# A change to a kernel

A Trainium2 kernel in raw Bass. Each change is traced through the code before it is run; then its result is given, and at the end why.

## The inputs

From the reference program:

~~~python
kernel_name = 'mk_flamingo_gated_d1_seqx_r8_16f9f3'
~~~

The reference program's inputs, by name, type and shape:

~~~text
x: float32 [8, 128, 512]
ctx_4096: float32 [8, 128, 512]
mask_BxSxS2_bk0: bool [8, 128, 128]
g_xattn: float32 [1]
g_ffn: float32 [1]
L0_xattn_position_bias: float32 [32, 128, 128]
L0_xattn_ln_weight: float32 [512]
L0_xattn_w_q: float32 [4096, 512]
L0_xattn_w_k: float32 [4096, 512]
L0_xattn_w_v: float32 [4096, 512]
L0_xattn_w_out: float32 [512, 4096]
L0_ffn_weight: float32 [512, 512]
L0_ffn_weight_scale: float32 [1]
L0_ffn_bias: float32 [512]
~~~

## The kernel

This version passes the check below. Parts that the changes do not touch are left out, as marked.

~~~python
from contextlib import ExitStack
import concourse.bass as bass
from concourse import mybir
ALU = mybir.AluOpType
ACT = mybir.ActivationFunctionType
F32 = mybir.dt.float32
F32R = mybir.dt.float32r
BF16 = mybir.dt.bfloat16
U8 = mybir.dt.uint8
P = 128
BANKS = 8
EPS = 1e-5
# ... lines 13 to 16 left out
class Part:
    def __init__(self, steps, first_step, first_split):
# ... lines 19 to 21 left out
        self.index = {step: n for n, step in enumerate(steps)}
        self.splits = [sum(s[0] not in UNSPLIT for s in steps[:n + 1]) for n in range(len(steps))]
    def bank(self, step):
        return (self.first_step + self.index[step]) % BANKS
    def done(self, step, i=0):
        return self.first_step + self.index[step] + 1 + i * len(self.steps)
    def split(self, step, i=0):
        return self.first_split + self.splits[self.index[step]] + i * self.splits[-1]
    def fillable(self, step, *operands, i=0):
        n = max([self.index[step] - BANKS + 1] + [self.index[s] + 1 for s in operands])
        return max(self.first_step + n, 0) + i * len(self.steps)
def flamingo_layer(nc, x, ctx_rows, mask, g_xattn, g_ffn, pos_bias, ln_weight, w_q, w_k, w_v, w_out,
                   w_ffn, w_ffn_scale, ffn_bias, out):
    B, L, D = x.shape
    HD = w_q.shape[0]
    H = HD // P
    C = D // P
    PAIRS = H // 2
    LOOPS = PAIRS - 2
    HB = B // 2
    assert L == P and D == 4 * P and HB * P == 512
# ... lines 43 to 57 stand in the diff
        ("V", j) for j in range(B // 2)]
    PROJECTIONS = ([("Q", 0, 0), ("Q", 0, 1)] + quarters("A", 0) + quarters("S", 0)
                   + [("Q", 1, 0), ("Q", 1, 1)] + quarters("A", 1)
                   + quarters("S", 1) + [("V", j) for j in range(B // 2)])
    BODY = PROJECTIONS + [("O", b) for b in range(B)]
    TAIL = [("LO", b) for b in range(6)] + [("YT", 0), ("LO", 6), ("LO", 7)]
    for b in range(1, B):
        TAIL += [("YT", b), ("F", b - 1)]
    TAIL += [("F", B - 1)]
    EPILOGUE = (PROJECTIONS[:12] + [("TF", j) for j in range(C)] + PROJECTIONS[12:]
# ... lines 68 to 73 left out
    assert len(ENTRY) % BANKS == 0 and len(BODY) % BANKS == 0 and len(BODY_UNITS) % 2 == 0
# ... lines 75 to 84 left out
    with ExitStack() as stack:
        def sb(name, shape, dtype):
            return stack.enter_context(nc.sbuf_tensor(name, shape, dtype))
        def sem(name):
            return stack.enter_context(nc.semaphore(name))
        banks = [stack.enter_context(nc.psum_tensor(f"bank{k}", [P, 512], F32)) for k in range(BANKS)]
# ... lines 91 to 93 left out
        ctxT = halves("ctxT", [P, C, B * P])
        wqT = halves("wqT", [P, C, P])
        wvT = halves("wvT", [P, C, 2 * P])
        def layout(*tensors):
            with ExitStack() as scope:
                return [scope.enter_context(nc.sbuf_tensor(*tensor)) for tensor in tensors]
        ctx_area, t_rows, tT_whole, kw_whole, _, kw_sets, kw_sums, _, xT_f32, _, staged, gathered = layout(
            ("ctx_area", [P, B, D], F32), ("t_rows", [P, HB, 4, 2 * P], F32),
            ("tT", [P, 2, 4, 2, 512], F32R), ("kw", [P, 2, 7, 2, P], F32R), ("kw_pad", [P, 512], F32),
            ("kw_sets", [P, 2, 5, 2, P], F32), ("kw_sums", [P, 3, 2, P], F32), ("sum_pad2", [P, 256], F32),
            ("xT_f32", [P, 2, D], F32), ("kept_pad", [P, 1024], F32),
            ("staged", [P, 4, 512], F32), ("gathered", [P, 4, 512], F32))
        xT_whole, attnT_whole, v_whole, pT_whole, woT_whole, qT_whole, attn_sum, attn_part, kT, scores_area = layout(
            ("xT", [P, 2, C, B * P], F32R), ("attnT", [P, 2, 2, B * P], F32R), ("v", [P, 2, B, 2 * P], F32R),
# ... lines 108 to 114 left out
        xT, attnT, v, pT, woT, qT, tT, kw = [
# ... lines 116 to 128 left out
        weight_f32 = sb("weight_f32", [P, 2, C, P], F32)
# ... lines 130 to 155 left out
        std = sb("std", [P, B], F32)
        rstd = sb("rstd", [P, B], F32)
        sqrt_dummy = sb("sqrt_dummy", [P, 1], F32)
        hvar = sb("hvar", [P, B], F32)
        rms = sb("rms", [P, B], F32)
        rrms = sb("rrms", [P, B], F32)
        shift = sb("shift", [P, B], F32)
        neg_mean = sb("neg_mean", [P, B], F32)
        bank_full = sem("bank_full")
# ... lines 165 to 183 stand in the diff
        u4_made = sem("u4_made")
        key_blocks = ("C11", "C12", "C21", "C22")
        block_ready = {name: sem(f"ready_{name}") for name in key_blocks}
        block_stored = {name: sem(f"stored_{name}") for name in key_blocks}
        keys_landed = [sem(f"keys_landed{s}") for s in range(2)]
        k_hi_ready = sem("k_hi_ready")
        k_ready = sem("k_ready")
        bounds_set = sem("bounds_set")
        ctx_landed = [sem(f"ctx_landed{b}") for b in range(B)]
# ... lines 193 to 253 left out
        def target(part, step):
            kind, n = step[0], step[1]
            bank = banks[part.bank(step)][:, :]
            four = bank.rearrange("p (c n) -> p c n", c=C)
            if kind == "TF":
                return [t[:, :, n * P:(n + 1) * P] for t in wfT] + [four]
            if kind == "PT":
                return [t[:, n * HB:(n + 1) * HB, :] for t in pT] + [four]
            if kind == "V":
                return [t[:, 2 * n:2 * n + 2, :] for t in v] + [bank.rearrange("p (b n) -> p b n", b=2)]
            assert kind == "Q"
            half = step[2]
# ... lines 266 to 272 stand in the diff
            rows_at = slice(b * P, (b + 1) * P)
            if kind == "TT":
                return [t[:, 2 * turn[2]:2 * turn[2] + 2, :, rows_at].rearrange("p t c n -> p (t c) n")
                        for t in tT] + [bank]
            return [t[:, :, rows_at] for t in ctxT] + [bank]
        def x_target(b):
            return [xT_f32[:, b % 2, :].rearrange("p (c n) -> p c n", c=C)] + [
                t[:, :, b * P:(b + 1) * P] for t in xT]
        def key_weights(name, u):
            whole = ("A11", "A12", "A21", "A22", "S4")
            if name in whole:
                return kw_sets[:, u % 2, whole.index(name), :, :]
            return kw_sums[:, ("S3", "S2", "S1").index(name), :, :]
# ... lines 286 to 291 stand in the diff
                flat, at = kw_sums[:, 0:1, :, :], slice(4, 5)
            else:
# ... lines 294 to 300 stand in the diff
        def weight_unit(units, unit):
            kind, s, _ = unit
            flat = weight_f32[:, (units.first_step + units.index[unit]) % 2, :, :]
            if kind in ("TO", "TP"):
                return raw_o[:, s, :].rearrange("p (c n) -> p c n", n=P), flat, *[
                    t[:, s, :].rearrange("p (c n) -> p c n", n=P) for t in (woT if kind == "TO" else woT_of_last)]
            if kind == "TV":
                return raw_v[:, :, s * P:(s + 1) * P], flat, *[t[:, :, s * P:(s + 1) * P] for t in wvT]
            return raw_q[:, :, s * P:(s + 1) * P], flat, *wqT
        def y_target(b):
            return [t[:, :, b * P:(b + 1) * P] for t in ctxT] + [
                banks[tail.bank(("YT", b))][:, :].rearrange("p (c n) -> p c n", c=C)]
        def blocks(part, step):
            bank = banks[part.bank(step)][:, :].rearrange("p (b t n) -> p b t n", b=2, t=2)
# ... lines 315 to 319 left out
        def pT_halves(half):
            return [pT_f32[:, half, :].rearrange("p (b n) -> p b n", b=HB)] + [
                t[:, half * HB:(half + 1) * HB, :] for t in pT]
        block = stack.enter_context(nc.Block())
        @block.sync
        def _(sp):
# ... lines 326 to 328 left out
            def load_q(pair):
                load_blocks(raw_q.rearrange("p c (k a) -> p c k a", a=32), lambda g: wq_blocks[pair, g], wq_landed)
            def load_k(pair):
                load_blocks(raw_k.rearrange("p c (k a) -> p c k a", a=32), lambda g: wk_blocks[pair, g], wk_landed)
            def load_v(pair):
                load_blocks(raw_v.rearrange("p c (k a) -> p c k a", a=32), lambda g: wv_blocks[pair, g], wv_landed)
            def load_o(pair):
                for s in range(2):
                    load_blocks(raw_o[:, s, :].rearrange("p (k a) -> p k a", a=32),
                                lambda g: wo_blocks[pair, g, :, s], wo_landed)
            def load_ctx(b):
                sp.dma_start(ctx_tile[b], ctx_rows[b]).then_inc(ctx_landed[b], 16)
            def load_keys(pair, s):
                sp.dma_start(kept_area[:, s, 1, :], keys[2 * pair + s]).then_inc(keys_landed[s], 16)
# ... lines 343 to 347 left out
                if b >= 2:
                    sp.wait_ge(xT_split, b - 1)
                for j in range(4):
                    sp.dma_start(xT_f32[32 * j:32 * (j + 1), b % 2, :].rearrange("p (c i q) -> p c i q", i=4, q=32),
                                 blocked_x[b].rearrange("(i p) (c j q) -> j p c i q", p=32, j=4, q=32)[j]
                                 ).then_inc(xT_landed[b % 2], 16)
            def store_block(name, u):
                s, half = int(name[1]) - 1, int(name[2]) - 1
                sp.wait_ge(block_ready[name], u + 1)
# ... lines 357 to 367 stand in the diff
                sp.dma_start(acc[:, 2 * j:2 * j + 2, :],
                             x[2 * j:2 * j + 2].rearrange("b p d -> p b d")).then_inc(x_landed[j], 16)
            sp.wait_ge(kw_turned, 4)
            load_k(2)
            sp.dma_start(ln_row, ln_weight.partition_broadcast(P)).then_inc(ln_landed, 16)
            sp.dma_start(mask_u8[:, :, :], mask.rearrange("b q k -> q b k")).then_inc(mask_landed, 16)
            sp.dma_start(pos[:, :, :], pos_pairs[0]).then_inc(pos_landed, 16)
# ... lines 375 to 381 stand in the diff
                    store_x_blocks(u - 5)
                if u + 3 < UNITS:
                    sp.wait_ge(kw_turned, 2 * (u + 3))
                    load_k(u + 3)
                store_block("C21", u)
                if 6 <= u < 6 + B:
                    load_xT(u - 6)
                store_block("C12", u)
                if u == 3:
                    load_q(0)
                    load_v(0)
                if u == UNITS - 6:
                    for name in key_blocks:
                        sp.wait_ge(block_stored[name], 16)
                    load_keys(0, 0)
                if u == UNITS - 2:
                    sp.wait_ge(kw_turned, 2 * UNITS)
# ... lines 399 to 401 left out
            for name in key_blocks:
                sp.wait_ge(block_stored[name], 16 * UNITS)
            load_keys(0, 1)
            def load_pos(pair):
                sp.wait_ge(bias_ready, 2 * pair)
                sp.dma_start(pos[:, :, :], pos_pairs[pair]).then_inc(pos_landed, 16)
            def transpose_blocks(pair, s):
                head = 2 * pair + s
# ... lines 410 to 449 left out
            sp.wait_ge(bank_full, epi.done(("TF", C - 1)))
# ... lines 451 to 462 left out
        def _(pool):
# ... lines 464 to 477 left out
            def normalize_probs(head, halves=(0, 1)):
                for half in halves:
                    pool.wait_ge(recips_ready, 2 * head + half + 1)
                    part = probs[:, half * HB:(half + 1) * HB, :]
                    factor = recips[:, half * HB:(half + 1) * HB].unsqueeze(2).to_broadcast([P, HB, P])
                    nc.gpsimd.tensor_tensor(part, part, factor, ALU.mult).then_inc(probs_ready, 1)
            def weight_lo(units, unit, i=0):
                _, flat, hi, lo = weight_unit(units, unit)
                pool.wait_ge(w_hi_ready, units.done(unit, i))
                nc.gpsimd.tensor_tensor(lo, flat, hi.bitcast(F32), ALU.subtract).then_inc(w_ready, 1)
# ... lines 488 to 497 left out
            def t_rows_of(b):
                near, far = ctx_tile[b], ctx_tile[b + HB]
                pool.wait_ge(ctx_landed[b], 16)
                pool.wait_ge(ctx_landed[b + HB], 16)
                half = D // 2
                for at, one, other, made in ((1, far[:, 0:half], near[:, 0:half], 0),
                                             (2, far[:, half:D], far[:, 0:half], 0),
                                             (0, far[:, half:D], t_rows[:, b, 1, :], 1),
                                             (3, near[:, half:D], t_rows[:, b, 0, :], 3)):
                    if made:
                        pool.wait_ge(t_rows_made[b], made)
                    nc.gpsimd.tensor_tensor(t_rows[:, b, at, :], one, other,
                                            ALU.subtract).then_inc(t_rows_made[b], 1)
            def sum_key_weights(name, u):
                one, other, op = {"S1": ("A21", "A22", ALU.add), "S2": ("S1", "A11", ALU.subtract),
# ... lines 513 to 543 stand in the diff
                    for group in ("A1", "S21", "S3"):
                        key_weights_lo(group, u + 1)
                if u == UNITS - 2:
                    weight_lo(entry_units, ("TQ", 0, 0))
                if u == UNITS - 1:
# ... lines 549 to 555 stand in the diff
            keys_lo_of(1, 0)
            add_bias_and_mask(1, 16, entry.done(("S", 0, 3)))
            normalize_probs(0)
            keys_lo_of(0, 1)
            weight_lo(entry_units, ("TQ", 0, 1))
            add_bias_and_mask(0, 32, entry.done(("S", 1, 3)))
            normalize_probs(1)
            transposed_probs_lo(0, 0)
            transposed_probs_lo(0, 1)
# ... lines 565 to 627 left out
        def _(act):
# ... lines 629 to 631 left out
            def split_hi(part, step, i=0):
                hi, _, bank = target(part, step)
                act.wait_ge(bank_full, part.done(step, i))
                nc.scalar.activation(hi, bank, ACT.Copy).then_inc(hi_ready, 1)
            def weight_hi(units, unit, last_use=None, i=0):
                _, flat, hi, _ = weight_unit(units, unit)
# ... lines 638 to 640 left out
                nc.scalar.activation(hi, flat, ACT.Copy).then_inc(w_hi_ready, 1)
            def attention_part(part, step, i=0):
# ... lines 643 to 646 left out
                nc.scalar.activation(attn_part[:, j % 2, :, :], blocks(part, step)[1],
                                     ACT.Copy).then_inc(attn_part_ready, 1)
            def attention_hi(part, step, i=0):
                act.wait_ge(evacuated, part.done(step, i))
                nc.scalar.activation(attn_slot(step)[0], attn_sum[:, step[2], :, :],
                                     ACT.Copy).then_inc(attn_hi_ready, 1)
# ... lines 653 to 665 left out
            def transposed_probs_hi(head, half, last_read):
# ... lines 667 to 670 left out
                nc.scalar.activation(hi, whole, ACT.Copy).then_inc(pT_hi_ready, 1)
            def exps(head, halves=(0, 1)):
                for half in halves:
                    act.wait_ge(max_ready, 2 * head + half + 1)
                    for b in range(half * HB, (half + 1) * HB):
# ... lines 676 to 680 left out
                nc.scalar.activation(acc[:, b, :], acc[:, b, :], ACT.Identity,
                                     scale=rstd[:, b:b + 1], bias=shift[:, b:b + 1]).then_inc(x_normalized, 1)
            def turn_hi(turn):
                hi, _, bank = turn_target(turn)
                act.wait_ge(turned, turn_index[turn] + 1)
                nc.scalar.activation(hi, bank, ACT.Copy).then_inc(turned_hi, 1)
            def xT_hi(b):
                whole, hi, _ = x_target(b)
                act.wait_ge(xT_landed[b % 2], 64 * (b // 2) + 64)
# ... lines 690 to 718 stand in the diff
                    act.wait_ge(var_ready, 1)
                    nc.scalar.activation(std[:, :], var_eps[:, :], ACT.Sqrt).then_inc(std_ready, 1)
                if u == 4:
                    act.wait_ge(var_ready, 2)
# ... lines 723 to 728 stand in the diff
                    key_weights_hi("S3", u + 1)
                    key_weights_hi("A22S4", u + 1)
                if 7 <= u < 7 + B:
                    xT_hi(u - 7)
                if u == UNITS - 3:
                    act.wait_ge(gates_landed, 32)
                    nc.scalar.activation(tanhs[:, :], gates[:, :], ACT.Tanh).then_inc(tanh_ready, 1)
                    weight_hi(entry_units, ("TQ", 0, 0))
                if u == UNITS - 2:
                    weight_hi(entry_units, ("TV", 0, 0))
                if u == UNITS - 1:
# ... lines 740 to 800 left out
            for j in range(C):
                hi, _, bank = target(epi, ("TF", j))
                act.wait_ge(bank_full, epi.done(("TF", j)))
                nc.scalar.activation(hi, bank, ACT.Copy, scale=scale_col[:, 0:1]).then_inc(hi_ready, 1)
# ... lines 805 to 816 left out
            def gate_acc(b):
                act.wait_ge(evacuated, epi.done(("O", b)))
                nc.scalar.activation(acc[:, b, :], acc[:, b, :], ACT.Copy,
# ... lines 820 to 827 left out
            def tail_std(b):
# ... lines 829 to 831 left out
                nc.scalar.activation(neg_mean[:, b:b + 1], mean_var[:, b, 0:1], ACT.Copy,
                                     scale=-1.0).then_inc(mean_negated, 1)
            def tail_rows(b):
                act.wait_ge(norm_ready, b + 1)
                act.wait_ge(mean_negated, b + 1)
                nc.scalar.activation(shift[:, b:b + 1], neg_mean[:, b:b + 1], ACT.Copy,
# ... lines 838 to 843 left out
            def split_y_hi(b):
                hi, _, bank = y_target(b)
                act.wait_ge(bank_full, tail.done(("YT", b)))
                nc.scalar.activation(hi, bank, ACT.Copy).then_inc(y_hi_ready, 1)
# ... lines 848 to 871 left out
        def _(pe):
            def transpose_chunks(bank, tile_of, n=C):
# ... lines 874 to 876 left out
            def products(bank, pairs):
                n = 3 * len(pairs)
                m = 0
                for stationary, moving in pairs:
                    for s, t in ((0, 0), (0, 1), (1, 0)):
                        last = nc.tensor.matmul(bank, stationary[s], moving[t], start=(m == 0), stop=(m == n - 1))
                        m += 1
                return last
            def both(pair, pick):
                return [pick(t) for t in pair]
            def project(part, step, i, *operands):
                half = step[2]
                pe.wait_ge(evacuated, part.fillable(step, *operands, i=i))
                products(banks[part.bank(step)][:, :],
                         [(both(wqT, lambda t: t[:, c, :]),
                           both(xT, lambda t: t[:, c, half * 512:(half + 1) * 512]))
                          for c in range(C)]).then_inc(bank_full, 1)
            def values(part, j, i, *operands):
                step = ("V", j)
                pe.wait_ge(evacuated, part.fillable(step, *operands, i=i))
                for b in (2 * j, 2 * j + 1):
                    last = products(banks[part.bank(step)][:, (b % 2) * 2 * P:(b % 2 + 1) * 2 * P],
                                    [(both(ctxT, lambda t: t[:, c, b * P:(b + 1) * P]),
                                      both(wvT, lambda t: t[:, c, :])) for c in range(C)])
# ... lines 901 to 904 left out
            def scores(part, s, j, pair, i=0):
                step = ("S", s, j)
                pe.wait_ge(evacuated, part.fillable(step, ("Q", s, j // 2), i=i))
                pe.wait_ge(k_ready, 4 * pair + 2 * s + j // 2 + 1)
                for b in (2 * j, 2 * j + 1):
                    last = two_pass(banks[part.bank(step)][:, (b % 2) * 2 * P:(b % 2 + 1) * 2 * P],
                                    both(qT, lambda t: t[:, b * P:(b + 1) * P]),
                                    kT[:, s, :, b * P:(b + 1) * P])
                last.then_inc(bank_full, 1)
            def attend(part, step, head, i=0):
# ... lines 915 to 921 left out
                for b in (2 * j, 2 * j + 1):
                    last = two_pass(banks[part.bank(step)][:, (b % 2) * 2 * P:(b % 2 + 1) * 2 * P],
                                    both(v, lambda t: t[:, b, s * P:(s + 1) * P]),
                                    pT_whole[:, :, b, :])
                last.then_inc(bank_full, 1)
            def project_out(part, step, attn, wo, i=0):
                b = step[1]
                pe.wait_ge(evacuated, part.fillable(step, i=i))
                products(banks[part.bank(step)][:, :],
                         [(both(attn, lambda t: t[:, s, b * P:(b + 1) * P]),
                           both(wo, lambda t: t[:, s, :])) for s in range(2)]).then_inc(bank_full, 1)
            pe.wait_ge(ident_ready, 1)
            def turn(step):
                n, kind, b = turn_index[step], step[0], step[1]
                if kind == "CT":
# ... lines 937 to 944 stand in the diff
            def ctx_quarter(inner, half):
                return lambda t, c: t[:, 2 * inner + c, half * 512:(half + 1) * 512]
            OPERANDS = {1: ("A11", ctxT, ctx_quarter(0, 0)), 2: ("A12", ctxT, ctx_quarter(1, 0)),
                        3: ("S4", ctxT, ctx_quarter(1, 1)), 4: ("A22", tT, lambda t, c: t[:, 3, c, :]),
# ... lines 949 to 961 stand in the diff
                for c in range(2):
                    for s, t in ((0, 0), (0, 1), (1, 0)):
                        last = nc.tensor.matmul(product_bank(product, u), kw[s][:, w, c, :], quarter(rows_T[t], c),
# ... lines 965 to 977 stand in the diff
            pe.wait_ge(w_ready, entry_units.done(("TQ", 0, 0)))
            project(entry, ("Q", 0, 0), 0)
            project(entry, ("Q", 0, 1), 0)
            pe.wait_ge(block_ready["C21"], UNITS)
            pe.wait_ge(block_ready["C12"], UNITS)
            for j in range(B // 2):
                scores(entry, 0, j, 0)
            pe.wait_ge(w_ready, entry_units.done(("TQ", 1, 0)))
# ... lines 986 to 1022 left out
            for j in range(C):
                pe.wait_ge(wf_landed[j // 2], 16)
                pe.wait_ge(evacuated, epi.fillable(("TF", j)))
                transpose_chunks(banks[epi.bank(("TF", j))],
# ... lines 1027 to 1038 left out
            for half in range(2):
# ... lines 1040 to 1042 left out
                transpose_chunks(banks[epi.bank(step)],
                                 lambda c: probs[:, half * HB + c, :]).then_inc(bank_full, 1)
# ... lines 1045 to 1051 left out
            def bank_freed(n):
                if n < BANKS:
                    pe.wait_ge(evacuated, tail.first_step + n - BANKS + 1)
                else:
                    kind, b = TAIL[n - BANKS]
                    pe.wait_ge({"LO": rows_added, "YT": y_split, "F": finished}[kind], b + 1)
            for n, (kind, b) in enumerate(TAIL):
                step = (kind, b)
                bank_freed(n)
                if kind == "LO":
                    pe.wait_ge(attn_ready, 4 * (H - 1) + b // 2 + 1)
                    products(banks[tail.bank(step)][:, :],
                             [(both(last_attnT, lambda t: t[:, s, b * P:(b + 1) * P]),
                               both(woT_of_last, lambda t: t[:, s, :])) for s in range(2)]).then_inc(bank_full, 1)
                elif kind == "YT":
                    pe.wait_ge(y_ready, b + 1)
                    transpose_chunks(banks[tail.bank(step)],
                                     lambda c: y_tile[b % 6][:, c * P:(c + 1) * P]).then_inc(bank_full, 1)
                else:
                    pe.wait_ge(y_split, b + 1)
                    products(banks[tail.bank(step)][:, :],
                             [(both(ctxT, lambda t: t[:, c, b * P:(b + 1) * P]),
                               both(wfT, lambda t: t[:, c, :])) for c in range(C)]).then_inc(bank_full, 1)
        @block.vector
        def _(dve):
# ... lines 1077 to 1085 left out
            def transpose_weights(units, unit, landed, i=0):
                source, flat, _, _ = weight_unit(units, unit)
                dve.wait_ge({"TQ": wq_landed, "TV": wv_landed, "TO": wo_landed, "TP": wo_landed}[unit[0]], landed)
                if units is not entry_units or units.index[unit] >= 2:
                    dve.wait_ge(w_ready, units.done(unit, i) - 2)
                nc.vector.transpose(flat, source).then_inc(w_transposed, 1)
            def score_steps(part, s, i, head):
# ... lines 1093 to 1097 left out
                    nc.vector.tensor_tensor(probs[:, 2 * j:2 * j + 2, :], blocks(part, ("S", s, j))[1],
                                            biases[:, 2 * j:2 * j + 2, :], ALU.add).then_inc(score_half_ready, 1)
                def add_first(j):
                    dve.wait_ge(score_half_ready, 4 * head + j + 1)
                    nc.vector.tensor_tensor(probs[:, 2 * j:2 * j + 2, :], blocks(part, ("S", s, j))[0],
                                            probs[:, 2 * j:2 * j + 2, :], ALU.add).then_inc(evacuated, 1)
                def maximum(half):
                    cols = slice(half * HB, (half + 1) * HB)
# ... lines 1106 to 1124 left out
            def block_probs(head, half, first=False):
# ... lines 1126 to 1129 left out
                nc.vector.transpose(blocked[:, half, :].rearrange("p (b n) -> p b n", b=HB),
                                    probs[:, half * HB:(half + 1) * HB, :]).then_inc(probs_blocked, 1)
            def invert_sums(head, half):
                cols = slice(half * HB, (half + 1) * HB)
# ... lines 1134 to 1138 left out
            def accumulate(part, step, i=0):
                b = step[1]
                dve.wait_ge(bank_full, part.done(step, i))
                nc.vector.tensor_tensor(acc[:, b, :], banks[part.bank(step)][:, :], acc[:, b, :],
                                        ALU.add).then_inc(evacuated, 1)
            def turn_lo(turn):
                _, lo, bank = turn_target(turn)
                hi = turn_target(turn)[0]
                dve.wait_ge(turned_hi, turn_index[turn] + 1)
                nc.vector.tensor_tensor(lo, bank, hi.bitcast(F32), ALU.subtract).then_inc(turned_split, 1)
            def t_rows_of(b):
                near, far = ctx_tile[b], ctx_tile[b + HB]
                dve.wait_ge(ctx_landed[b], 16)
                dve.wait_ge(ctx_landed[b + HB], 16)
                half = D // 2
                for at, one, other, made in ((1, far[:, 0:half], near[:, 0:half], 0),
                                             (2, far[:, half:D], far[:, 0:half], 0),
                                             (0, far[:, half:D], t_rows[:, b, 1, :], 1),
                                             (3, near[:, half:D], t_rows[:, b, 0, :], 3)):
                    if made:
                        dve.wait_ge(t_rows_made[b], made)
                    nc.vector.tensor_tensor(t_rows[:, b, at, :], one, other,
# ... lines 1161 to 1179 stand in the diff
                    dve.wait_ge(x_landed[b // 2], 16)
                nc.vector.bn_stats(stats[:, b, :], acc[:, b, :]).then_inc(dve_chain, 1)
                links[0] += 1
            def variance():
                dve.wait_ge(dve_chain, links[0])
                for b in range(B):
                    nc.vector.bn_aggr(mean_var[:, b, :], stats[:, b, :]).then_inc(dve_chain, 1)
                    links[0] += 1
                dve.wait_ge(dve_chain, links[0])
# ... lines 1189 to 1204 left out
                                               scalar=rrms[:, b:b + 1], in1=ln_row,
                                               op0=ALU.mult, op1=ALU.mult).then_inc(ln_rows_ready, 1)
            def block_rows(b):
                dve.wait_ge(ln_rows_ready, b + 1)
                if b >= 1:
                    dve.wait_ge(x_blocks_stored, 16 * b)
                nc.vector.transpose(x_blocks, rows[:, b % 2, :]).then_inc(x_blocked, 1)
            def xT_lo(b):
# ... lines 1213 to 1233 stand in the diff
                add_product(7, u, u2, u2_made, u3, u3_made)
                add_to_block("C22", 5, u, u3, u3_made)
                if u + 2 < UNITS:
# ... lines 1237 to 1248 stand in the diff
                                            ALU.mult, ALU.add).then_inc(mask_ready, 1)
                if u == 4:
                    rms_factors()
                    dve.wait_ge(ln_landed, 16)
                if 4 <= u < 4 + B:
                    weigh_rows(u - 4)
                if 7 <= u < 7 + B:
                    xT_lo(u - 7)
                if 4 <= u < 4 + B:
                    block_rows(u - 4)
                if u == UNITS - 4:
                    transpose_weights(entry_units, ("TQ", 0, 0), 64)
                if u == UNITS - 3:
                    transpose_weights(entry_units, ("TV", 0, 0), 64)
                if u == UNITS - 2:
# ... lines 1264 to 1343 left out
            for j in range(C):
# ... lines 1345 to 1365 left out
            def add_gated(b):
# ... lines 1367 to 1369 left out
                nc.vector.scalar_tensor_tensor(out=acc[:, b, :], in0=banks[tail.bank(step)][:, :],
# ... lines 1371 to 1391 left out
            def finish(b):
# ... lines 1393 to 1395 left out
                nc.vector.scalar_tensor_tensor(out=out_rows[b], in0=banks[tail.bank(step)][:, :],
# ... lines 1397 to 1446 left out
~~~

## The check

Each version is built for the chip and then run in the instruction-level simulator with its race detector on. The run must end, and the outputs must be finite and agree with the reference within bounds. A version can fail by a data race, a semaphore race, a deadlock, NaN or inf, wrong values, a read of memory that it has not written, or a refusal by the build. The simulator fills memory that was never written with NaN and refuses most reads of bytes that still belong to an earlier tile. The race detector takes semaphore waits and drains, with what follows from them, as order. Queue order serves between TensorE's matmuls and transposes, except in the row-tile case below; on another engine it does not order a compute instruction's write after an earlier compute instruction's read, whatever the distance. It also counts as data races, when nothing orders them, two engines on one PSUM bank and 32-partition quadrant, reads included; two matmuls from different row tiles of one tiling mode into one bank and quadrant; and two Pool instructions in which different Q7 cores both read or both write the same 16 partitions, the cores being counted from each operand's start partition. A wait on an engine's compute instruction covers its earlier compute instructions. Most reads of SBUF or PSUM bytes last written under another tensor's name are refused, padding included.

## Change 1, to the kernel above

~~~diff
--- before.py
+++ after.py
@@ -43,15 +43,11 @@
     UNITS = PAIRS
     PRODUCTS = [1, 2, 6, 5, 7, 4, 3]
     KEY_WEIGHTS = ["A11", "A12", "S2", "S1", "S3", "A22", "S4"]
-    TURNS = []
-    for b in range(HB):
-        TURNS += [("CT", b), ("CT", b + HB)]
-        if b >= 1:
-            TURNS += [("TT", b - 1, 0), ("TT", b - 1, 1)]
-    TURNS += [("TT", HB - 1, 0), ("TT", HB - 1, 1)]
-    CONTEXT_TURNS = len(TURNS)
+    TT_ORDER = [0, 3, 1, 2]
+    TURNS = [("CT", b) for b in range(B)] + [("TT", b, pair) for b in TT_ORDER for pair in range(2)]
     turn_index = {turn: n for n, turn in enumerate(TURNS)}
-    CONTEXT_IN = turn_index[("CT", B - 1)] + 1
+    PLAIN = ["C11", "C21", "C12", "C22"]
+    PLAIN_BANK = {"C11": 0, "C21": 1, "C22": 2, "C12": 3}
     def quarters(kind, s):
         return [(kind, s, j) for j in range(B // 2)]
     ENTRY = [("Q", 0, 0), ("Q", 0, 1)] + quarters("S", 0) + [("Q", 1, 0), ("Q", 1, 1)] + quarters("S", 1) + [
@@ -165,19 +161,20 @@
         hi_ready = sem("hi_ready")
         evacuated = sem("evacuated")
         turned = sem("turned")
+        turned_hi = sem("turned_hi")
+        turned_split = sem("turned_split")
+        t_rows_made = [sem(f"t_rows_made{b}") for b in range(HB)]
+        kw_turned = sem("kw_turned")
         x_blocked = sem("x_blocked")
         x_blocks_stored = sem("x_blocks_stored")
         xT_landed = [sem(f"xT_landed{n}") for n in range(2)]
         xT_hi_ready = sem("xT_hi_ready")
         xT_split = sem("xT_split")
-        turned_hi = sem("turned_hi")
-        turned_split = sem("turned_split")
-        t_rows_made = [sem(f"t_rows_made{b}") for b in range(HB)]
-        kw_turned = sem("kw_turned")
         sums_made = sem("sums_made")
         kw_hi = {name: sem(f"kw_hi_{name}") for name in ("A1", "S21", "S3", "A22S4")}
         kw_ready = {name: sem(f"kw_ready_{name}") for name in ("A1", "S21", "S3", "A22S4")}
         product_done = [None] + [sem(f"product{n}_done") for n in range(1, 8)]
+        plain_done = sem("plain_done")
         p1_copied = sem("p1_copied")
         u2_made = sem("u2_made")
         u3_made = sem("u3_made")
@@ -266,7 +263,7 @@
             return [t[:, half * 512:(half + 1) * 512] for t in qT] + [bank]
         def turn_bank(turn):
             n = turn_index[turn]
-            return banks[n % BANKS]
+            return banks[n if n < B else HB + n % HB]
         def turn_target(turn):
             kind, b = turn[0], turn[1]
             bank = turn_bank(turn)[:, :].rearrange("p (c n) -> p c n", c=C)
@@ -286,6 +283,8 @@
         def key_weight_group(group, u):
             if group == "A1":
                 flat, at = kw_sets[:, u % 2, 0:2, :, :], slice(0, 2)
+            elif group == "S21" and u == 0:
+                flat, at = kw_sets[:, 0, 2:4, :, :], slice(2, 4)
             elif group == "S21":
                 flat, at = kw_sums[:, 1:3, :, :], slice(2, 4)
             elif group == "S3":
@@ -294,7 +293,7 @@
                 flat, at = kw_sets[:, u % 2, 3:5, :, :], slice(5, 7)
             return [t.rearrange("p w c n -> p (w c n)") for t in (flat, kw[0][:, at], kw[1][:, at])]
         def product_bank(product, u):
-            return banks[(len(PRODUCTS) * u + PRODUCTS.index(product)) % 6][:, :]
+            return banks[(len(PRODUCTS) * (u - 1) + PRODUCTS.index(product)) % 6][:, :]
         def key_half(s, half):
             at = slice(half * 512, (half + 1) * 512)
             return kept_area[:, s, 1, at], kT[:, s, 0, at], kT[:, s, 1, at]
@@ -357,11 +356,10 @@
                 sp.dma_start(keys[2 * u + s, :, half * 512:(half + 1) * 512],
                              staged[:, key_blocks.index(name), :]).then_inc(block_stored[name], 16)
             load_ctx(0)
-            load_ctx(HB)
+            load_ctx(1)
             load_k(0)
-            for b in range(1, HB):
+            for b in range(2, B):
                 load_ctx(b)
-                load_ctx(b + HB)
             sp.wait_ge(kw_turned, 2)
             load_k(1)
             for j in range(B // 2):
@@ -375,7 +373,13 @@
             sp.dma_start(gates[:, 0:1], g_xattn.partition_broadcast(P)).then_inc(gates_landed, 16)
             sp.dma_start(gates[:, 1:2], g_ffn.partition_broadcast(P)).then_inc(gates_landed, 16)
             sp.dma_start(scale_col[:, :], w_ffn_scale.partition_broadcast(P)).then_inc(scale_landed, 16)
-            for u in range(UNITS):
+            store_block("C11", 0)
+            store_block("C21", 0)
+            sp.wait_ge(kw_turned, 6)
+            load_k(3)
+            store_block("C12", 0)
+            store_block("C22", 0)
+            for u in range(1, UNITS):
                 store_block("C11", u)
                 store_block("C22", u)
                 if 5 <= u < 5 + B:
@@ -513,31 +517,31 @@
                                   "S3": ("A11", "A21", ALU.subtract), "S4": ("A12", "S2", ALU.subtract)}[name]
                 if name == "S1":
                     pool.wait_ge(kw_turned, 2 * u + 2)
-                if u >= 1 and name in ("S1", "S3"):
-                    pool.wait_ge(kw_ready["S21" if name == "S1" else "S3"], u)
-                if u >= 2 and name == "S4":
-                    pool.wait_ge(kw_ready["A22S4"], u - 1)
+                    pool.wait_ge(kw_ready["S21"], u)
+                if u >= 2 and name == "S3":
+                    pool.wait_ge(kw_ready["S3"], u - 1)
+                if u >= 3 and name == "S4":
+                    pool.wait_ge(kw_ready["A22S4"], u - 2)
                 if name in ("S2", "S4"):
-                    pool.wait_ge(sums_made, 4 * u + (1 if name == "S2" else 2))
+                    pool.wait_ge(sums_made, 4 * u - 4 + (1 if name == "S2" else 2))
                 nc.gpsimd.tensor_tensor(key_weights(name, u), key_weights(one, u), key_weights(other, u),
                                         op).then_inc(sums_made, 1)
             def key_weights_lo(group, u):
                 flat, hi, lo = key_weight_group(group, u)
-                pool.wait_ge(kw_hi[group], u + 1)
+                pool.wait_ge(kw_hi[group], u + 1 if group in ("A1", "S21") else u)
                 nc.gpsimd.tensor_tensor(lo, flat, hi.bitcast(F32), ALU.subtract).then_inc(kw_ready[group], 1)
             def keys_lo_of(s, pair):
                 for half in range(2):
                     landed, hi, lo = key_half(s, half)
                     pool.wait_ge(k_hi_ready, 4 * pair + 2 * s + half + 1)
                     nc.gpsimd.tensor_tensor(lo, landed, hi.bitcast(F32), ALU.subtract).then_inc(k_ready, 1)
+            key_weights_lo("A1", 0)
+            key_weights_lo("S21", 0)
+            t_rows_of(0)
             t_rows_of(1)
-            t_rows_of(2)
-            for name in ("S1", "S2", "S3", "S4"):
-                sum_key_weights(name, 0)
-            for group in ("A1", "S21", "S3"):
-                key_weights_lo(group, 0)
             for u in range(UNITS):
-                key_weights_lo("A22S4", u)
+                if u >= 1:
+                    key_weights_lo("A22S4", u)
                 if u + 1 < UNITS:
                     for name in ("S1", "S2", "S3", "S4"):
                         sum_key_weights(name, u + 1)
@@ -549,7 +553,7 @@
                     keys_lo_of(0, 0)
             weight_lo(entry_units, ("TV", 0, 0))
             pool.wait_ge(mask_ready, 1)
-            pool.wait_ge(u3_made, UNITS)
+            pool.wait_ge(u3_made, UNITS - 1)
             add_bias_and_mask(0, 16)
             weight_lo(entry_units, ("TV", 1, 0))
             weight_lo(entry_units, ("TQ", 1, 0))
@@ -690,29 +694,49 @@
                 nc.scalar.activation(hi, whole, ACT.Copy).then_inc(xT_hi_ready, 1)
             def key_weights_hi(group, u):
                 flat, hi, _ = key_weight_group(group, u)
-                act.wait_ge(*{"A1": (kw_turned, 2 * u + 1), "S21": (sums_made, 4 * u + 2),
-                              "S3": (sums_made, 4 * u + 3), "A22S4": (sums_made, 4 * u + 4)}[group])
-                if u >= 1:
-                    act.wait_ge(product_done[{"A1": 2, "S21": 5, "S3": 7, "A22S4": 3}[group]], u)
+                if u == 0:
+                    act.wait_ge(kw_turned, {"A1": 1, "S21": 2}[group])
+                else:
+                    act.wait_ge(*{"A1": (kw_turned, 2 * u + 1), "S21": (sums_made, 4 * u - 2),
+                                  "S3": (sums_made, 4 * u - 1), "A22S4": (sums_made, 4 * u)}[group])
+                if u == 1 and group in ("A1", "S21"):
+                    act.wait_ge(plain_done, PLAIN.index("C12" if group == "A1" else "C22") + 1)
+                if u >= 2:
+                    act.wait_ge(product_done[{"A1": 2, "S21": 5, "S3": 7, "A22S4": 3}[group]], u - 1)
                 nc.scalar.activation(hi, flat, ACT.Copy).then_inc(kw_hi[group], 1)
             def copy_p1(u):
-                act.wait_ge(product_done[1], u + 1)
-                if u >= 1:
-                    act.wait_ge(u2_made, u)
+                act.wait_ge(product_done[1], u)
+                if u >= 2:
+                    act.wait_ge(u2_made, u - 1)
                 nc.scalar.activation(p1, product_bank(1, u), ACT.Copy).then_inc(p1_copied, 1)
+            def copy_plain(name):
+                act.wait_ge(plain_done, PLAIN.index(name) + 1)
+                nc.scalar.activation(staged[:, key_blocks.index(name), :], banks[PLAIN_BANK[name]][:, :],
+                                     ACT.Copy).then_inc(block_ready[name], 1)
             def keys_hi(s, pair):
                 for half in range(2):
                     landed, hi, _ = key_half(s, half)
                     act.wait_ge(keys_landed[s], 16 * pair + 16)
                     nc.scalar.activation(hi, landed, ACT.Copy).then_inc(k_hi_ready, 1)
-            for turn in TURNS[:CONTEXT_TURNS]:
-                if turn == ("TT", 2, 0):
-                    key_weights_hi("A1", 0)
-                turn_hi(turn)
-            for group in ("S21", "S3", "A22S4"):
-                key_weights_hi(group, 0)
+            turn_hi(("CT", 0))
+            turn_hi(("CT", 1))
+            key_weights_hi("A1", 0)
+            turn_hi(("CT", 2))
+            turn_hi(("CT", 3))
+            key_weights_hi("S21", 0)
+            for b in range(HB, B):
+                turn_hi(("CT", b))
+            copy_plain("C11")
+            for pair in range(2):
+                turn_hi(("TT", TT_ORDER[0], pair))
+            copy_plain("C21")
+            for b in TT_ORDER[1:3]:
+                for pair in range(2):
+                    turn_hi(("TT", b, pair))
+            copy_plain("C12")
             for u in range(UNITS):
-                copy_p1(u)
+                if u >= 1:
+                    copy_p1(u)
                 if u + 1 < UNITS:
                     key_weights_hi("A1", u + 1)
                 if u == 3:
@@ -723,6 +747,10 @@
                     nc.scalar.activation(rms[:, :], hvar[:, :], ACT.Sqrt).then_inc(std_ready, 1)
                 if 4 <= u < 4 + B:
                     normalize_x(u - 4)
+                if u == 0:
+                    for pair in range(2):
+                        turn_hi(("TT", TT_ORDER[3], pair))
+                    copy_plain("C22")
                 if u + 1 < UNITS:
                     key_weights_hi("S21", u + 1)
                 if u + 1 < UNITS:
@@ -937,8 +965,8 @@
                     pe.wait_ge(ctx_landed[b], 16)
                 else:
                     pe.wait_ge(t_rows_made[b], 4)
-                if n >= BANKS:
-                    pe.wait_ge(turned_split, n - BANKS + 1)
+                if n >= B:
+                    pe.wait_ge(turned_split, n - HB + 1)
                 tile_of = {"CT": lambda c: ctx_tile[b][:, c * P:(c + 1) * P],
                            "TT": lambda c: t_rows[:, b, 2 * step[-1] + c // 2, c % 2 * P:(c % 2 + 1) * P]}[kind]
                 transpose_chunks(turn_bank(step), tile_of).then_inc(turned, 1)
@@ -949,13 +977,17 @@
                         5: ("S1", tT, lambda t, c: t[:, 1, c, :]), 6: ("S2", tT, lambda t, c: t[:, 0, c, :]),
                         7: ("S3", tT, lambda t, c: t[:, 2, c, :])}
             def multiply(product, u):
-                group, used, value = {1: ("A1", block_ready["C11"], u), 2: ("A1", u2_made, u),
-                                      6: ("S21", block_ready["C22"], u), 5: ("S21", u3_made, u),
+                group, used, value = {1: ("A1", block_ready["C11"], u), 2: ("A1", u2_made, u - 1),
+                                      6: ("S21", block_ready["C22"], u), 5: ("S21", u3_made, u - 1),
                                       7: ("S3", block_ready["C21"], u), 4: ("A22S4", block_ready["C12"], u),
-                                      3: ("A22S4", p1_copied, u + 1)}[product]
-                pe.wait_ge(kw_ready[group], u + 1)
+                                      3: ("A22S4", p1_copied, u)}[product]
+                pe.wait_ge(kw_ready[group], u + 1 if group in ("A1", "S21") else u)
                 if value >= 1:
                     pe.wait_ge(used, value)
+                elif product == 2:
+                    pe.wait_ge(block_ready["C21"], 1)
+                elif product == 5:
+                    pe.wait_ge(block_ready["C12"], 1)
                 name, rows_T, quarter = OPERANDS[product]
                 w = KEY_WEIGHTS.index(name)
                 m = 0
@@ -965,13 +997,33 @@
                                                 start=(m == 0), stop=(m == 5))
                         m += 1
                 last.then_inc(product_done[product], 1)
-            for step in TURNS[:CONTEXT_TURNS]:
-                turn(step)
-            pe.wait_ge(turned_split, CONTEXT_IN)
-            for u in range(UNITS):
+            def multiply_plain(name):
+                s, half = int(name[1]) - 1, int(name[2]) - 1
+                pe.wait_ge(kw_ready["S21" if s else "A1"], 1)
+                pe.wait_ge(turned_split, (half + 1) * HB)
+                products(banks[PLAIN_BANK[name]][:, :],
+                         [(both(kw, lambda t: t[:, 2 * s + c // 2, c % 2, :]),
+                           both(ctxT, lambda t: t[:, c, half * 512:(half + 1) * 512]))
+                          for c in range(C)]).then_inc(plain_done, 1)
+            for b in range(6):
+                turn(("CT", b))
+            multiply_plain("C11")
+            turn(("CT", 6))
+            turn(("CT", 7))
+            multiply_plain("C21")
+            for pair in range(2):
+                turn(("TT", TT_ORDER[0], pair))
+            multiply_plain("C12")
+            for b in TT_ORDER[1:3]:
+                for pair in range(2):
+                    turn(("TT", b, pair))
+            multiply_plain("C22")
+            for pair in range(2):
+                turn(("TT", TT_ORDER[3], pair))
+            for u in range(1, UNITS):
                 for product in PRODUCTS:
-                    if u == 0 and product == 6:
-                        pe.wait_ge(turned_split, CONTEXT_TURNS)
+                    if u == 1 and product == 6:
+                        pe.wait_ge(turned_split, len(TURNS))
                     multiply(product, u)
             pe.wait_ge(block_ready["C22"], UNITS)
             pe.wait_ge(xT_split, B)
@@ -1161,19 +1213,20 @@
                                             ALU.subtract).then_inc(t_rows_made[b], 1)
             def turn_key_weights(u):
                 dve.wait_ge(wk_landed, 64 * (u + 1))
-                if u >= 2:
-                    dve.wait_ge(kw_ready["A22S4"], u - 1)
-                    dve.wait_ge(sums_made, 4 * (u - 1))
+                if u == 2:
+                    dve.wait_ge(kw_ready["S21"], 1)
+                if u >= 3:
+                    dve.wait_ge(kw_ready["A22S4"], u - 2)
+                    dve.wait_ge(sums_made, 4 * (u - 2))
                 for s in range(2):
                     nc.vector.transpose(kw_sets[:, u % 2, 2 * s:2 * s + 2, :, :].rearrange("p w c n -> p (w c) n"),
                                         raw_k[:, :, s * P:(s + 1) * P]).then_inc(kw_turned, 1)
             def add_product(product, u, rest, rest_made, total, made):
-                dve.wait_ge(product_done[product], u + 1)
-                dve.wait_ge(rest_made, u + 1)
+                dve.wait_ge(product_done[product], u)
+                dve.wait_ge(rest_made, u)
                 nc.vector.tensor_tensor(total, product_bank(product, u), rest, ALU.add).then_inc(made, 1)
             def add_to_block(name, product, u, rest, rest_made):
-                if u >= 1:
-                    dve.wait_ge(block_stored[name], 16 * u)
+                dve.wait_ge(block_stored[name], 16 * u)
                 add_product(product, u, rest, rest_made, staged[:, key_blocks.index(name), :], block_ready[name])
             def row_stats(b):
                 if b % 2 == 0:
@@ -1213,21 +1266,22 @@
                 whole, hi, lo = x_target(b)
                 dve.wait_ge(xT_hi_ready, b + 1)
                 nc.vector.tensor_tensor(lo, whole, hi.bitcast(F32), ALU.subtract).then_inc(xT_split, 1)
-            t_rows_of(0)
             turn_lo(("CT", 0))
-            turn_lo(("CT", HB))
+            turn_lo(("CT", 1))
             turn_key_weights(0)
-            turn_lo(("CT", 1))
-            turn_lo(("CT", HB + 1))
-            turn_lo(("TT", 0, 0))
-            turn_lo(("TT", 0, 1))
+            for b in range(2, B):
+                turn_lo(("CT", b))
             t_rows_of(3)
-            for turn in TURNS[6:CONTEXT_TURNS]:
-                if turn == ("TT", 2, 0):
-                    turn_key_weights(1)
-                turn_lo(turn)
+            for pair in range(2):
+                turn_lo(("TT", TT_ORDER[0], pair))
+            turn_key_weights(1)
+            t_rows_of(2)
+            for b in TT_ORDER[1:]:
+                for pair in range(2):
+                    turn_lo(("TT", b, pair))
+            turn_key_weights(2)
             dve.wait_ge(bounds_set, 2)
-            for u in range(UNITS):
+            for u in range(1, UNITS):
                 add_to_block("C11", 2, u, p1, p1_copied)
                 add_product(6, u, p1, p1_copied, u2, u2_made)
                 add_product(5, u, u2, u2_made, u4, u4_made)
@@ -1237,12 +1291,11 @@
                     turn_key_weights(u + 2)
                 add_to_block("C21", 4, u, u3, u3_made)
                 add_to_block("C12", 3, u, u4, u4_made)
-                if u < 3:
-                    for b in range(3 * u, min(3 * u + 3, B)):
+                if u < 4:
+                    for b in range(3 * u - 3, min(3 * u, B)):
                         row_stats(b)
-                if u == 2:
+                if u == 3:
                     variance()
-                if u == 3:
                     norm_factors()
                     dve.wait_ge(mask_landed, 16)
                     nc.vector.tensor_scalar(mask_add[:, :, :], mask_u8[:, :, :], -MASKED, MASKED,
~~~

### Trace

1. Hunks in order.
 - TURNS becomes eight CT turns, then the TT turns of rows 0, 3, 1, 2. PLAIN and PLAIN_BANK are new (banks 0, 1, 3, 2 for C11, C21, C12, C22).
 - Semaphores move; `plain_done` is added.
 - `turn_bank` now gives banks 0-7, then banks 4-7 in rotation.
 - `key_weight_group("S21", 0)` reads `kw_sets[:, 0, 2:4]`.
 - `product_bank` counts from `u - 1`.
 - SP: context loads are reordered, unit 0 stores are separate, and the loop starts at 1.
 - Pool: sum and lo counts shift, `t_rows_of` covers 0 and 1, and the `u3_made` wait is `UNITS - 1`.
 - ACT: hi counts shift, `copy_plain` is added and turns are interleaved.
 - PE: turn wait, `multiply` waits and `multiply_plain` change; the loop starts at 1.
 - DVE: key turns and waits shift, the loop starts at 1 and the statistics move.

2. Do the turns reuse a bank early? Turn 8 uses bank 4 + 8 % 4 = 4, last used by turn 4. It waits `turned_split` >= 8 - 4 + 1 = 5, so turn 4 is split. Turn 12 waits 9, covering turn 8. Turn 15 waits 12, covering turn 11 in bank 7. DVE issues `turn_lo` in TURNS order and ACT does the same for `turn_hi`, so the counts name the right turns.

3. Plain products. C11 writes bank 0 after `turned_split` >= 4, so turns 0-3 have left banks 0-3. C21 uses the same wait. C12 and C22 wait 8, which covers all CT halves. Weights: indices `2 * s + c // 2` give A11, A12 for s = 0 and slots 2, 3 for s = 1, filled from A21, A22 by the new S21 branch. These are plain products over four chunks, numerically the same keys. Each group starts with start=True and the bank is otherwise idle.

4. Could the startup deadlock? PE needs `kw_ready["A1"]` 1 for C11. DVE turns weights 0 after CT 0 and CT 1, ACT converts them before CT 2, and Pool makes lo first. CT 4 and CT 5 were issued ahead on PE. ACT copies C11 after CT 7 hi, while PE issues C11 before CT 6, so it progresses. ACT `key_weights_hi("A1", 1)` waits `kw_turned` 3, from DVE after the row-0 TT turns, and `plain_done` 3, the C12 product, which PE issues before row 3. SP waits `kw_turned` 6, reached by `turn_key_weights(2)`, which needs `wk_landed` 192 from `load_k(2)`, already issued. No cycle.

5. Weight reuse. `key_weights_hi("A1", 1)` overwrites slots 0:2 after C12, their last reader; S21 waits 4, after C22. S3 and A22S4 have no unit 0 user. For u = 2, hi waits product count 1, which is unit 1. Sums: unit 1 makes 1-4; S21 waits 4u - 2 = 2, S3 waits 3, A22S4 waits 4. For u = 15 these are 58, 59, 60, out of 60 made. `turn_key_weights(2)` overwrites set 0 after `kw_ready["S21"]` 1, which covers the earlier A1 lo on Pool and both hi reads through their semaphores. `turn_key_weights(3)` waits A22S4 lo 1 and sums 4, the unit 1 values. These close.

6. Product banks, first trips. Unit 1 in order 1, 2, 6, 5, 7, 4, 3 takes banks 0, 1, 2, 3, 4, 5, 0. Products 1, 2, 6, 5 wait `block_ready` of C11, C21, C22, C12 at 1, matching the plain tenants of banks 0, 1, 2, 3. Banks 4 and 5 are freed by `pe.wait_ge(turned_split, len(TURNS))`. Product 3 waits `p1_copied` 1. Unit 2 takes 1, 2, 3, 4, 5, 0, 1. Product 1 waits C11 at 2 (product 2's reader), product 2 waits `u2_made` 1, product 6 waits C22 at 2, 5 waits `u3_made` 1, 7 waits C21 at 2, 4 waits C12 at 2, 3 waits `p1_copied` 2. The rotation is safe inside the loop.

7. Staged blocks. `copy_plain` writes each `staged` block and gives `block_ready` 1. SP stores it, and DVE unit 1 waits `block_stored` 16. Pool's `u3_made` wait of UNITS - 1 matches the additions made. Statistics at u = 1, 2, 3 cover rows 0-2, 3-5, 6-7, then `variance()`; ACT waits `var_ready` at u = 3, after having issued all unit 3 weights at u = 2. No stall.

8. The handover to ENTRY needs UNITS. The x chain ends at `xT_lo(u - 7)` with u = 14, so UNITS >= 15. In the passing code the last unit's product k has bank (UNITS - 1 + k) % 6. After `block_ready["C22"]` UNITS, PE fills ENTRY banks 0 and 1 for Q; it waits C21 and C12 only before scores, whose first banks are 2 and 3. With UNITS = 16, the old banks for 1, 2, 6, 5, 7, 4, 3 were 3, 4, 5, 0, 1, 2, 3. C22's wait covered products 5 and 7 in banks 0 and 1, and the C21 and C12 waits covered banks 2 and 3. That fits 16 exactly, with ENTRY starting at bank 0 (`Part` arguments are left out).

9. The same with the change: base 7 * 14 = 98, 98 % 6 = 2, so unit 15 takes 2, 3, 4, 5, 0, 1, 2. Product 7 is in bank 0, product 4 in bank 1, product 3 in bank 2. PE waits `block_ready["C22"]` 16 and `xT_split` 8, then `w_ready`, then writes Q 0 0 to bank 0 and Q 0 1 to bank 1. Bank 0's reader is the `u3` addition, earlier on DVE than the C22 addition: covered. Bank 1's reader is `add_to_block("C21", 4, 15, ...)`, issued by DVE after C22.

10. Does another wait cover that read? `xT_split` 8 comes from u = 14, before it. `w_ready` for TQ 0 0 comes from Pool at u = 14, with no dependence on the unit 15 C21 addition. `part.fillable(("Q", 0, 1))` is max(1 - 7, 0) = 0 with a first step of 0, no wait. `pe.wait_ge(block_ready["C21"], UNITS)` stands after both projects. The C21 addition may also be held by `block_stored["C21"]` 240. So the matmul into bank 1 and the DVE read of bank 1 are unordered; the Trainium skill's PSUM page says a TensorE write and a VectorE read on one bank and quadrant collide and are not arbitrated.

11. Weighing: startup, weight slots and counts hold. The shifted rotation leaves the final product 4 in bank 1, where Q 0 1 writes without waiting for its reader. The race detector should report it before wrong values matter. The remaining doubt is UNITS: at 15 the last `xT_split` would cover the read, though the placement of the old waits points to 16. A data race is forecast.

Verdict before the run: it fails with a data race (chance of passing: 12 in 100).

### Result

The version failed with a data race.

~~~text
PsumBankConflict: PSUM bank conflict (core 0): PE WRITE(bank1) and the earlier DVE READ(bank1) both use PSUM bank 1, partitions 0-31, and nothing orders them: the earlier instruction is DVE instruction #211 and engine PE is only synchronized with DVE instructions through #210.
Prior Instruction I-4895 : DVE TensorTensor wait:S[u3_made]>=15 out=[dt.float32@staged_set+1024:[[2048, 128], [1, 512]]] in=[dt.float32@bank1_set:[[512, 128], [1, 512]], dt.float32@gathered_set:[[2048, 128], [1, 512]]] op=AluOpType.add  update:S[ready_C21]++1
Current Instruction I-3067 :  PE Matmult wait:S[evacuated]>=0 out=[dt.float32@bank1_set:[[512, 128], [1, 512]]] in=[dt.float32r@xT_set+512:[[8192, 128], [1, 512]], dt.float32r@wqT_set:[[1024, 128], [1, 128]]] start_tensor_calc=True stop_tensor_calc=False tile_size=(128, 128) tile_position=(0, 0) 
~~~

## Trying a fix

Steps 9 and 10 found it: I-3067 is `("Q", 0, 1)` writing bank1, I-4895 the last C21 addition, DVE #211, while PE is ordered only through #210. The repair moves the C21 wait ahead of that projection; bank 2 already has its C12 wait.

~~~diff
--- before.py
+++ after.py
@@ -1030,6 +1030,6 @@
             pe.wait_ge(w_ready, entry_units.done(("TQ", 0, 0)))
             project(entry, ("Q", 0, 0), 0)
+            pe.wait_ge(block_ready["C21"], UNITS)
             project(entry, ("Q", 0, 1), 0)
-            pe.wait_ge(block_ready["C21"], UNITS)
             pe.wait_ge(block_ready["C12"], UNITS)
             for j in range(B // 2):
~~~

The wait puts the first matmul into bank 1 after its last DVE reader. DVE issues that addition before any ENTRY work, and its store wait is for unit 14, so no cycle forms. The first scores still wait for C12, which frees bank 2; banks 3 to 5 have earlier readers. The counts stay equal. What remains is a second fault in the entry code that is left out, hidden until now. Chance of passing: 85 in 100.

The patched version passed the check.

The run confirms that the C21 wait between the two projections closes the race and that no deadlock follows; it was not run on a chip. This cures the fault, giving up only the overlap of `("Q", 0, 1)` with the last C21 addition. "before any ENTRY work" is false: `transpose_weights(entry_units, ("TQ", 0, 0), 64)` stands at `u == UNITS - 4`. It waits for nothing from `("Q", 0, 1)`. No second fault showed.

## Why change 1 failed

A bank's next writer has to wait for its last reader, and `product_bank`, now counted from `u - 1`, changed which product is last in each bank. Before the change 7 * 15 = 105 and 105 % 6 = 3, so product 4 lay in bank 2, whose next tenant, S 0 0, stood behind the C21 wait.

The Trainium skill's PSUM page says hardware does not arbitrate a TensorE write against a VectorE read in one bank and quadrant, so a chip is exposed too (not run).

The trace in hindsight. The forecast was right, and steps 9 and 10 decided it. One detail of step 4 is loose: before CT 2 ACT converts only the A1 half of weights 0, and the S21 half follows CT 3; C11 needs only A1, so the conclusion stands. The doubt of steps 8 and 11 over UNITS is settled by `u3_made>=15`: the last unit is 15, so UNITS is 16. Step 8 rested on left-out `Part` arguments for ENTRY starting at bank 0; the bank of the reported matmul confirms it.

To carry over. When a change shifts a rotating PSUM bank index or drops a trip from it, recompute the last trip's banks and check the waits of the next phase's first writers against each bank's last reader.
